# A change to a kernel

A Trainium2 kernel in Tile for eight cores. Each change is traced through the code before it is run; then its result is given, and at the end why.

## The inputs

From the reference program:

~~~python
kernel_name = 'mk_hybrid_d1_jaxref_r8_591ad9'
~~~

The reference program's inputs, by name, type and shape, before any split over the cores:

~~~text
L0_attn_a_hidden_states: bfloat16 [8, 512, 128]
L0_attn_a_ln_weight: bfloat16 [128]
L0_attn_a_ln_bias: bfloat16 [128]
L0_attn_a_k_weight: bfloat16 [512, 128]
L0_attn_a_q_weight: bfloat16 [512, 128]
L0_attn_a_bias: bfloat16 [128]
L0_attn_b_w_qkv: bfloat16 [384, 128]
L0_attn_b_w_out: bfloat16 [128, 128]
L0_ffn_gate_w: bfloat16 [128, 8]
L0_ffn_gate_b: bfloat16 [8]
L0_ffn_w1: bfloat16 [8, 128, 512]
L0_ffn_b1: bfloat16 [8, 512]
L0_ffn_w2: bfloat16 [8, 512, 128]
L0_ffn_b2: bfloat16 [8, 128]
L0_ffn_ws1: bfloat16 [128, 512]
L0_ffn_bs1: bfloat16 [512]
L0_ffn_ws2: bfloat16 [512, 128]
L0_ffn_bs2: bfloat16 [128]
~~~

## The kernel

This version passes the check below. Lines that stand in the diff are not repeated here, as marked.

~~~python
import contextlib
import math
import concourse.bass as bass
from concourse import mybir
F32 = mybir.dt.float32
F16 = mybir.dt.float16
BF16 = mybir.dt.bfloat16
U32 = mybir.dt.uint32
AF = mybir.ActivationFunctionType
OP = mybir.AluOpType
ET = mybir.EngineType
# ... lines 12 to 17 stand in the diff
    nc = tc.nc
    x_d = ins["L0_attn_a_hidden_states"]
    out_d = outs[0]
    with contextlib.ExitStack() as st:
# ... lines 22 to 28 stand in the diff
        st.enter_context(tc.manual_schedule(engines={ET.Activation, ET.PE, ET.SP}))
        def ctile(shape, dt, name):
            return cp.tile(shape, dt, name=name)
        def wtile(shape, dt, name):
            return wp.tile(shape, dt, name=name)
        x_nat = ctile([128, 4, 128], BF16, "x_nat")
        k_nat = ctile([128, 4, 128], BF16, "k_nat")
        q_sb = ctile([128, 4, 128], BF16, "q_sb")
        w1_sb = ctile([128, 9, 512], BF16, "w1_sb")
        w1b = ctile([128, 9, 512], BF16, "w1b")
        w1p = ctile([128, 9, 512], BF16, "w1p")
        w2_sb = ctile([128, 9, 4, 128], BF16, "w2_sb")
# ... lines 41 to 47 stand in the diff
        lnb = ctile([128, 128], BF16, "lnb")
# ... lines 49 to 56 stand in the diff
        ld(x_nat[:], x_d[:].rearrange("b (p n) h -> p (b n) h", n=4))
# ... lines 58 to 81 stand in the diff
        idh = ctile([128, 128], F16, "idh")
        idb = ctile([128, 128], BF16, "idb")
        iota8 = ctile([128, 8], F32, "iota8")
        bmask = ctile([128, 128], F32, "bmask")
# ... lines 86 to 92 stand in the diff
                                fill=0.0, base=0, pattern=[[-8, 16], [0, 8]], channel_multiplier=1)
        nc.gpsimd.affine_select(out=bm3, in_=bm3, compare_op=OP.is_ge, fill=0.0,
                                base=7, pattern=[[8, 16], [0, 8]], channel_multiplier=-1)
        def cbias(v, name):
            t = ctile([128, 1], F32, name)
            nc.vector.memset(t[:], v)
# ... lines 99 to 126 stand in the diff
            for i in range(n):
                nc.tensor.transpose(pt[:, i * 128:(i + 1) * 128], src[:, i, :], ident[:])
            o = wtile([128, n * 128], dt, tag)
            nc.vector.tensor_copy(o[:], pt[:])
# ... lines 131 to 443 stand in the diff
~~~

## The check

Each version is built for the chip and then run in the instruction-level simulator with its race detector on. The run must end, and the outputs must be finite and agree with the reference within bounds. A version can fail by a data race, a semaphore race, a deadlock, NaN or inf, wrong values, a read of memory that it has not written, or a refusal by the build. The simulator fills memory that was never written with NaN and refuses most reads of bytes that still belong to an earlier tile. Tile gives a tile its slot at its first write; tiles of one tag take their slots in the order in which the code first writes them, while other ready work may be reordered; a deadlock over slots is found when the kernel is built. The race detector takes semaphore waits and drains, with what follows from them, as order. Queue order serves between TensorE's matmuls and transposes, except in the row-tile case below; on another engine it does not order a compute instruction's write after an earlier compute instruction's read, whatever the distance. It also counts as data races, when nothing orders them, two engines on one PSUM bank and 32-partition quadrant, reads included; two matmuls from different row tiles of one tiling mode into one bank and quadrant; and two Pool instructions in which different Q7 cores both read or both write the same 16 partitions, the cores being counted from each operand's start partition. A wait on an engine's compute instruction covers its earlier compute instructions. Most reads of SBUF or PSUM bytes last written under another tensor's name are refused, padding included.

## Change 1, to the kernel above

~~~diff
--- before.py
+++ after.py
@@ -12,6 +12,8 @@
 PSUM = bass.MemoryType.PSUM
 EXPERTS = [8, 0, 1, 2, 3, 4, 5, 6, 7]
 QC = math.pi / 4 + 1e-6
+CH = [[0], [1, 2], [3]]
+NCH = len(CH)
 def input_shard_spec():
     return {"L0_attn_a_hidden_states": (("core_a", "core_b", "hbm"), None, None)}
 def kernel(tc, ins, outs):
@@ -22,7 +24,7 @@
         cp = st.enter_context(tc.tile_pool(name="const", bufs=1))
         wp = st.enter_context(tc.tile_pool(name="work", bufs=1))
         rp = st.enter_context(tc.tile_pool(name="rot", bufs=2))
-        hp = st.enter_context(tc.tile_pool(name="hrot", bufs=3))
+        hp = st.enter_context(tc.tile_pool(name="hrot", bufs=4))
         pmm = st.enter_context(tc.tile_pool(name="pmm", bufs=2, space=PSUM))
         py = st.enter_context(tc.tile_pool(name="py", bufs=2, space=PSUM))
         pmisc = st.enter_context(tc.tile_pool(name="pmisc", bufs=2, space=PSUM))
@@ -41,7 +43,7 @@
         b2_sb = ctile([9, 128], BF16, "b2_sb")
         gw_sb = ctile([128, 8], BF16, "gw_sb")
         gwb = ctile([128, 8], BF16, "gwb")
-        gwp = ctile([128, 8], F16, "gwp")
+        gwp = ctile([128, 8], BF16, "gwp")
         wqkv_nat = ctile([128, 3, 128], BF16, "wqkv_nat")
         wout_nat = ctile([128, 128], BF16, "wout_nat")
         lnw = ctile([128, 128], BF16, "lnw")
@@ -49,8 +51,6 @@
         ab = ctile([128, 128], BF16, "ab")
         ones32 = ctile([128, 128], F32, "ones32")
         nc.vector.memset(ones32[:], 1.0)
-        nc.gpsimd.memset(w1b[0:1, 8, :], 0.0)
-        nc.gpsimd.memset(gwb[0:1, :], 0.0)
         def row(d):
             return d.rearrange("(o h) -> o h", o=1)
         ld = nc.sync.dma_start
@@ -58,24 +58,25 @@
         nc.scalar.dma_start(k_nat[:], ins["L0_attn_a_k_weight"][:].rearrange("(p k) h -> p k h", k=4))
         ld(lnw[:], row(ins["L0_attn_a_ln_weight"][:]).broadcast_to([128, 128]))
         ld(lnb[:], row(ins["L0_attn_a_ln_bias"][:]).broadcast_to([128, 128]))
-        ld(gw_sb[1:128, :], ins["L0_ffn_gate_w"][1:128, :])
-        ld(gw_sb[0:1, :], row(ins["L0_ffn_gate_b"][:]))
-        ld(gwb[1:128, :], ins["L0_ffn_gate_w"][0:1, :].broadcast_to([127, 8]))
-        ld(w1_sb[1:128, 8, :], ins["L0_ffn_ws1"][1:128, :])
-        ld(w1_sb[0:1, 8, :], row(ins["L0_ffn_bs1"][:]))
-        ld(w1b[1:128, 8, :], ins["L0_ffn_ws1"][0:1, :].broadcast_to([127, 512]))
-        ld(q_sb[:], ins["L0_attn_a_q_weight"][:].rearrange("(p k) h -> p k h", k=4))
-        ld(ab[:], row(ins["L0_attn_a_bias"][:]).broadcast_to([128, 128]))
-        ld(w1_sb[0:1, 0:8, :], ins["L0_ffn_b1"][:].rearrange("(o e) h -> o e h", o=1))
+        ld(w1_sb[0:127, 8, :], ins["L0_ffn_ws1"][0:127, :])
+        ld(w1b[0:127, 8, :], ins["L0_ffn_ws1"][127:128, :].broadcast_to([127, 512]))
         for g in range(2):
             s = slice(4 * g, 4 * g + 4)
-            ld(w1_sb[1:128, s, :], ins["L0_ffn_w1"][s, 1:128, :].rearrange("e d h -> d e h"))
-            ld(w1b[1:128, s, :], ins["L0_ffn_w1"][s, 0, :].rearrange("(o e) h -> o e h", o=1).broadcast_to([127, 4, 512]))
+            ld(w1_sb[0:127, s, :], ins["L0_ffn_w1"][s, 0:127, :].rearrange("e d h -> d e h"))
+            ld(w1b[0:127, s, :], ins["L0_ffn_w1"][s, 127, :].rearrange("(o e) h -> o e h", o=1).broadcast_to([127, 4, 512]))
             if g == 0:
+                ld(q_sb[:], ins["L0_attn_a_q_weight"][:].rearrange("(p k) h -> p k h", k=4))
+                ld(ab[:], row(ins["L0_attn_a_bias"][:]).broadcast_to([128, 128]))
+                ld(w1p[127:128, 8, :], row(ins["L0_ffn_bs1"][:]))
+                ld(w1p[127:128, 0:8, :], ins["L0_ffn_b1"][:].rearrange("(o e) h -> o e h", o=1))
+                ld(gw_sb[0:127, :], ins["L0_ffn_gate_w"][0:127, :])
+                ld(gwb[0:127, :], ins["L0_ffn_gate_w"][127:128, :].broadcast_to([127, 8]))
+                ld(gwp[127:128, :], row(ins["L0_ffn_gate_b"][:]))
                 ld(w2_sb[:, 8], ins["L0_ffn_ws2"][:].rearrange("(k p) h -> p k h", p=128))
-                ld(b2_sb[0:8, :], ins["L0_ffn_b2"][:])
-                ld(b2_sb[8:9, :], row(ins["L0_ffn_bs2"][:]))
-            ld(w2_sb[:, s], ins["L0_ffn_w2"][s].rearrange("e (k p) h -> p e k h", p=128))
+        ld(w2_sb[:, 0:4], ins["L0_ffn_w2"][0:4].rearrange("e (k p) h -> p e k h", p=128))
+        ld(b2_sb[0:8, :], ins["L0_ffn_b2"][:])
+        ld(b2_sb[8:9, :], row(ins["L0_ffn_bs2"][:]))
+        ld(w2_sb[:, 4:8], ins["L0_ffn_w2"][4:8].rearrange("e (k p) h -> p e k h", p=128))
         ld(wqkv_nat[:], ins["L0_attn_b_w_qkv"][:].rearrange("(t p) d -> p t d", p=128))
         ld(wout_nat[:], ins["L0_attn_b_w_out"][:])
         id32 = ctile([128, 128], F32, "id32")
@@ -86,7 +87,7 @@
         nc.gpsimd.affine_select(out=id32[:], in_=ones32[:], compare_op=OP.is_equal, fill=0.0, base=0,
                                 pattern=[[-1, 128]], channel_multiplier=1)
         nc.vector.tensor_copy(idh[:], id32[:])
-        nc.gpsimd.memset(w1b[0:1, 0:8, :], 0.0)
+        nc.vector.tensor_copy(idb[:], id32[:])
         nc.gpsimd.iota(iota8[:], pattern=[[1, 8]], base=0, channel_multiplier=0, allow_small_or_imprecise_dtypes=True)
         bm3 = bmask[:].rearrange("p (h e) -> p h e", e=8)
         nc.gpsimd.affine_select(out=bm3, in_=ones32[:].rearrange("p (h e) -> p h e", e=8), compare_op=OP.is_ge,
@@ -99,28 +100,20 @@
             return t
         bias_rs = cbias(10.0 * math.log(2.0), "bias_rs")
         bias_e17 = cbias(1e-17, "bias_e17")
-        bias_q = cbias(QC, "bias_q")
         mhalf = ctile([128, 4], F32, "mhalf")
         nc.vector.memset(mhalf[:], -0.5)
-        H2 = [slice(0, 2), slice(2, 4)]
-        def rsqrt_ss(out, ss, floor, w, tag):
-            t = wtile([128, w], F32, tag + "t")
-            nc.vector.tensor_scalar(t[:], ss, floor, 2.0 ** 20, op0=OP.max, op1=OP.mult)
-            t2 = wtile([128, w], F32, tag + "u")
-            nc.scalar.activation(t2[:], t[:], AF.Ln)
-            nc.scalar.activation(out, t2[:], AF.Exp, bias=bias_rs[:], scale=-0.5)
-        def stats(src, tag):
-            stt = wtile([128, 2, 6], F32, tag + "st")
-            mv = wtile([128, 2, 2], F32, tag + "mv")
-            for n in range(2):
+        def stats(src, nt, tag):
+            stt = wtile([128, nt, 6], F32, tag + "st")
+            mv = wtile([128, nt, 2], F32, tag + "mv")
+            for n in range(nt):
                 nc.vector.bn_stats(stt[:, n, :], src[:, n, :])
                 nc.vector.bn_aggr(mv[:, n, :], stt[:, n, :])
             return mv
-        def rstd_pool(mv, tag):
-            v = wtile([128, 2], F32, tag + "ve")
+        def rstd_pool(mv, nt, tag):
+            v = wtile([128, nt], F32, tag + "ve")
             nc.vector.tensor_scalar(v[:], mv[:, :, 1], 1e-5, None, op0=OP.add)
-            r = wtile([128, 2], F32, tag + "rs")
-            nc.gpsimd.tensor_tensor(r[:], v[:], mhalf[:, 0:2], OP.pow)
+            r = wtile([128, nt], F32, tag + "rs")
+            nc.gpsimd.tensor_tensor(r[:], v[:], mhalf[:, 0:nt], OP.pow)
             return r
         def transposes(src, n, dt, ident, tag):
             pt = pmisc.tile([128, n * 128], dt, tag="misc", name=tag + "p")
@@ -131,313 +124,340 @@
             return o
         nc.scalar.preload_act_table_set("natural_log_exp_and_others")
         junk = rp.tile([128, 128], BF16, name="junk")
-        z = [None, None]
-        mv1 = [stats(x_nat[:, H2[h], :], f"l1{h}") for h in range(2)]
-        for h in range(2):
-            rl = wtile([128, 2], F32, f"l1rl{h}")
-            rs = wtile([128, 2], F32, f"l1rs{h}")
-            nc.scalar.activation(rl[:], mv1[h][:, :, 1], AF.Ln, bias=bias_e17[:])
-            nc.scalar.activation(rs[:], rl[:], AF.Exp, scale=-0.5)
-            xh = wtile([128, 2, 128], F16, f"xh{h}")
-            for n in range(2):
-                nc.vector.tensor_scalar(xh[:, n, :], x_nat[:, 2 * h + n, :], mv1[h][:, n, 0:1], rs[:, n:n + 1],
-                                        op0=OP.subtract, op1=OP.mult)
-            z[h] = wtile([128, 2, 128], F16, f"z{h}")
-            nc.vector.tensor_tensor(z[h][:], xh[:], lnw[:, None, :].broadcast_to([128, 2, 128]), OP.mult)
-            nc.vector.tensor_tensor(z[h][:], z[h][:], lnb[:, None, :].broadcast_to([128, 2, 128]), OP.add)
         kss = wtile([128, 4], F32, "kss")
-        for k in range(4):
-            nc.scalar.activation(junk[:], k_nat[:, k, :], AF.Square, accum_out=kss[:, k:k + 1])
+        rl = wtile([128, 4], F32, "rl")
+        rs0 = wtile([128, 4], F32, "rs0")
+        mv1 = [None] * 4
+        z = [None] * 4
+        zss = wtile([128, 4], F32, "zss")
+        zsm = wtile([128, 4], F32, "zsm")
+        zr = wtile([128, 4], F32, "zr")
+        for t in range(4):
+            mv1[t] = stats(x_nat[:, t:t + 1, :], 1, f"l1{t}")
+        for t in range(4):
+            nc.scalar.activation(rl[:, t:t + 1], mv1[t][:, 0, 1:2], AF.Ln, bias=bias_e17[:])
+            nc.scalar.activation(rs0[:, t:t + 1], rl[:, t:t + 1], AF.Exp, scale=-0.5)
+            nc.scalar.activation(junk[:], k_nat[:, t, :], AF.Square, accum_out=kss[:, t:t + 1])
+        krt = wtile([128, 4], F32, "krt")
+        nc.vector.tensor_scalar(krt[:], kss[:], 1e-24, 2.0 ** 20, op0=OP.max, op1=OP.mult)
         kr = wtile([128, 4], F32, "kr")
-        rsqrt_ss(kr[:], kss[:], 1e-24, 4, "kr")
+        nc.scalar.activation(krt[:], krt[:], AF.Ln)
+        nc.scalar.activation(kr[:], krt[:], AF.Exp, bias=bias_rs[:], scale=-0.5)
+        for t in range(4):
+            zt = wtile([128, 128], F16, f"zt{t}")
+            nc.vector.scalar_tensor_tensor(zt[:], x_nat[:, t, :], mv1[t][:, 0, 0:1], lnw[:], op0=OP.subtract, op1=OP.mult)
+            z[t] = wtile([128, 128], F16, f"z{t}")
+            nc.vector.scalar_tensor_tensor(z[t][:], zt[:], rs0[:, t:t + 1], lnb[:], op0=OP.mult, op1=OP.add)
+            zj = wtile([128, 128], BF16, f"zj{t}")
+            nc.vector.tensor_tensor_reduce(zj[:], z[t][:], z[t][:], 1.0, 0.0, OP.mult, OP.add, zss[:, t:t + 1])
+            nc.vector.tensor_scalar(zsm[:, t:t + 1], zss[:, t:t + 1], 1e-24, 2.0 ** 20, op0=OP.max, op1=OP.mult)
+            nc.scalar.activation(zsm[:, t:t + 1], zsm[:, t:t + 1], AF.Ln)
+            nc.scalar.activation(zr[:, t:t + 1], zsm[:, t:t + 1], AF.Exp, bias=bias_rs[:], scale=-0.5)
         kn = wtile([128, 4, 128], F16, "kn")
         for k in range(4):
             nc.vector.tensor_scalar(kn[:, k, :], k_nat[:, k, :], kr[:, k:k + 1], None, op0=OP.mult)
         kT = transposes(kn, 4, F16, idh, "kT")
-        qT = [None, None]
-        for h in range(2):
-            zss = wtile([128, 2], F32, f"zss{h}")
-            for n in range(2):
-                nc.scalar.activation(junk[:], z[h][:, n, :], AF.Square, accum_out=zss[:, n:n + 1])
-            zr = wtile([128, 2], F32, f"zr{h}")
-            rsqrt_ss(zr[:], zss[:], 1e-24, 2, f"zr{h}")
-            qn = wtile([128, 2, 128], F16, f"qn{h}")
-            for n in range(2):
-                nc.vector.tensor_scalar(qn[:, n, :], z[h][:, n, :], zr[:, n:n + 1], None, op0=OP.mult)
-            qT[h] = transposes(qn, 2, F16, idh, f"qT{h}")
         lds = []
-        for h in range(2):
-            ps = pmm.tile([128, 4, 256], F32, tag="mm1", name="ps")
+        for t in range(4):
+            qn = wtile([128, 1, 128], F16, f"qn{t}")
+            nc.vector.tensor_scalar(qn[:, 0, :], z[t][:], zr[:, t:t + 1], None, op0=OP.mult)
+            qT = transposes(qn, 1, F16, idh, f"qT{t}")
+            ps = pmm.tile([128, 4, 128], F32, tag="mm1", name="ps")
             for k in range(4):
-                nc.tensor.matmul(ps[:, k, :], lhsT=kT[:, k * 128:(k + 1) * 128], rhs=qT[h][:], start=True, stop=True)
-            s = rp.tile([128, 4, 256], F32, tag="s", name="s")
+                nc.tensor.matmul(ps[:, k, :], lhsT=kT[:, k * 128:(k + 1) * 128], rhs=qT[:], start=True, stop=True)
+            s = rp.tile([128, 4, 128], F32, tag="s", name="s")
             nc.vector.tensor_scalar(s[:], ps[:], 1.0 - 1e-6, -1.0 + 1e-6, op0=OP.min, op1=OP.max)
-            l1 = rp.tile([128, 4, 256], F16, tag="l1", name="l1")
-            l2 = rp.tile([128, 4, 256], F16, tag="l2", name="l2")
+            l1 = rp.tile([128, 4, 128], F16, tag="l1", name="l1")
+            l2 = rp.tile([128, 4, 128], F16, tag="l2", name="l2")
             nc.scalar.activation(l1[:], s[:], AF.Ln, bias=1.0, scale=1.0)
             nc.scalar.activation(l2[:], s[:], AF.Ln, bias=1.0, scale=-1.0)
-            ldt = rp.tile([128, 4, 256], F16, tag="ld", name="ld")
+            ldt = wtile([128, 4, 128], F16, f"ld{t}")
             nc.vector.tensor_tensor(ldt[:], l1[:], l2[:], OP.subtract)
             lds.append(ldt)
         nc.scalar.preload_act_table_set("sigmoid_and_others")
-        atans = []
-        for h in range(2):
-            t = rp.tile([128, 4, 256], F32, tag="t", name="t")
-            nc.scalar.activation(t[:], lds[h][:], AF.Tanh, scale=0.25)
-            a = rp.tile([128, 4, 256], F32, tag="a", name="a")
-            nc.scalar.activation(a[:], t[:], AF.Arctan)
-            atans.append(a)
+        atans = [wtile([128, 4, 128], F32, f"a{t}") for t in range(4)]
+        ths = [wtile([128, 4, 128], F32, f"th{t}") for t in range(4)]
+        def tanh(t):
+            nc.scalar.activation(ths[t][:], lds[t][:], AF.Tanh, scale=0.25)
+        def atan(t):
+            nc.scalar.activation(atans[t][:], ths[t][:], AF.Arctan)
+        tanh(0)
+        for t in range(1, 4):
+            tanh(t)
+            atan(t - 1)
+        atan(3)
         nc.scalar.preload_act_table_set("gelu_and_others")
-        nc.vector.tensor_tensor(gwp[:], gw_sb[:], gwb[:], OP.subtract)
-        for i, e in enumerate(EXPERTS):
-            eng = nc.vector if i in (0, 1, 3) else nc.gpsimd
-            eng.tensor_tensor(w1p[:, e, :], w1_sb[:, e, :], w1b[:, e, :], OP.subtract)
-        def attn_a_back(h):
-            a = atans[h]
-            y1 = rp.tile([128, 4, 256], F16, tag="y1", name="y1")
-            nc.vector.tensor_scalar(y1[:], a[:], QC, None, op0=OP.add)
-            y2 = rp.tile([128, 4, 256], F16, tag="y2", name="y2")
+        for e in EXPERTS:
+            nc.gpsimd.tensor_tensor(w1p[0:127, e, :], w1_sb[0:127, e, :], w1b[0:127, e, :], OP.subtract)
+        nc.vector.tensor_tensor(gwp[0:127, :], gw_sb[0:127, :], gwb[0:127, :], OP.subtract)
+        x1 = [wtile([128, len(c), 128], F32, f"x1_{i}") for i, c in enumerate(CH)]
+        x2 = [wtile([128, len(c), 128], F32, f"x2_{i}") for i, c in enumerate(CH)]
+        x3 = [wtile([128, len(c), 128], F32, f"x3_{i}") for i, c in enumerate(CH)]
+        mine = [wtile([128, len(c), 128], BF16, f"mine{i}") for i, c in enumerate(CH)]
+        xb = wtile([128, 4, 128], F32, "xb")
+        BT = [wtile([128, 4, 128], F16, f"BT{t}") for t in range(4)]
+        def ychain(t):
+            y1 = rp.tile([128, 4, 128], F16, tag="y1", name="y1")
+            nc.vector.tensor_scalar(y1[:], atans[t][:], QC, None, op0=OP.add)
+            y2 = rp.tile([128, 4, 128], F16, tag="y2", name="y2")
             nc.vector.tensor_tensor(y2[:], y1[:], y1[:], OP.mult)
             nc.vector.tensor_tensor(y2[:], y2[:], y2[:], OP.mult)
             nc.vector.tensor_tensor(y2[:], y2[:], y2[:], OP.mult)
-            BT = rp.tile([128, 4, 256], F16, tag="BT", name="BT")
-            nc.vector.tensor_tensor(BT[:], y2[:], y1[:], OP.mult)
-            yield
-            px = py.tile([128, 2, 128], F32, tag="y", name="px")
-            for n in range(2):
-                for k in range(4):
-                    nc.tensor.matmul(px[:, n, :], lhsT=BT[:, k, n * 128:(n + 1) * 128], rhs=q_sb[:, k, :],
-                                     start=(k == 0), stop=(k == 3))
-            yield
-            xss = wtile([128, 2], F32, f"xss{h}")
-            for n in range(2):
+            nc.vector.tensor_tensor(BT[t][:], y2[:], y1[:], OP.mult)
+        def mm_px(px, t):
+            for k in range(4):
+                nc.tensor.matmul(px, lhsT=BT[t][:, k, :], rhs=q_sb[:, k, :], start=(k == 0), stop=(k == 3))
+        def attn_a_back(c):
+            tiles = CH[c]
+            nt = len(tiles)
+            px = py.tile([128, nt, 128], F32, tag="y", name="px")
+            for n, t in enumerate(tiles):
+                mm_px(px[:, n, :], t)
+                yield
+            xss = wtile([128, nt], F32, f"xss{c}")
+            for n in range(nt):
                 nc.scalar.activation(junk[:], px[:, n, :], AF.Square, accum_out=xss[:, n:n + 1])
-            xsm = wtile([128, 2], F32, f"xsm{h}")
+            xsm = wtile([128, nt], F32, f"xsm{c}")
             nc.vector.tensor_scalar(xsm[:], xss[:], 1e-24 * (math.pi / 2) ** 18, None, op0=OP.max)
-            xr = wtile([128, 2], F32, f"xr{h}")
-            nc.gpsimd.tensor_tensor(xr[:], xsm[:], mhalf[:, 0:2], OP.pow)
-            x1 = wtile([128, 2, 128], F32, f"x1{h}")
-            for n in range(2):
-                nc.vector.scalar_tensor_tensor(x1[:, n, :], px[:, n, :], xr[:, n:n + 1], xb[:, 2 * h + n, :],
+            xr = wtile([128, nt], F32, f"xr{c}")
+            nc.gpsimd.tensor_tensor(xr[:], xsm[:], mhalf[:, 0:nt], OP.pow)
+            for n, t in enumerate(tiles):
+                nc.vector.scalar_tensor_tensor(x1[c][:, n, :], px[:, n, :], xr[:, n:n + 1], xb[:, t, :],
                                                op0=OP.mult, op1=OP.add)
-            res["x1", h] = x1
-            yield
-        xb = wtile([128, 4, 128], F32, "xb")
-        nc.vector.tensor_tensor(xb[:], x_nat[:], ab[:, None, :].broadcast_to([128, 4, 128]), OP.add)
+            yield
+        xn = [wtile([128, len(c), 128], BF16, f"xnf{i}") for i, c in enumerate(CH)]
+        comb = [wtile([128, len(c), 16], F16, f"comb{i}") for i, c in enumerate(CH)]
+        for i in range(NCH):
+            nc.vector.memset(xn[i][:, :, 127:128], 1.0)
+            nc.vector.memset(comb[i][:], 0.0)
+            nc.vector.memset(comb[i][:, :, 8:9], 1.0)
         res = {}
-        xn = [wtile([128, 2, 128], F16, f"xnf{h}") for h in range(2)]
-        comb = [wtile([128, 2, 16], F16, f"comb{h}") for h in range(2)]
-        for h in range(2):
-            nc.vector.memset(xn[h][:, :, 0:1], 1.0)
-            nc.vector.memset(comb[h][:], 0.0)
-            nc.vector.memset(comb[h][:, :, 8:9], 1.0)
-        def ffn_pre(xin, h, tag):
-            mv = stats(xin, tag)
-            rs = rstd_pool(mv, tag)
-            for n in range(2):
-                nc.vector.tensor_scalar(xn[h][:, n, 1:128], xin[:, n, 1:128], mv[:, n, 0:1], rs[:, n:n + 1],
+        def ffn_pre(xin, c, tag, slack=0):
+            nt = len(CH[c])
+            mv = stats(xin, nt, tag)
+            rs = rstd_pool(mv, nt, tag)
+            for n in range(nt):
+                nc.vector.tensor_scalar(xn[c][:, n, 0:127], xin[:, n, 0:127], mv[:, n, 0:1], rs[:, n:n + 1],
                                         op0=OP.subtract, op1=OP.mult)
-            yield
-            xT = transposes(xn[h], 2, F16, idh, tag + "xT")
-            yield
-            pl = pmisc.tile([128, 2, 8], F32, tag="misc", name="pl")
-            for n in range(2):
+            for _ in range(slack):
+                yield
+            xT = transposes(xn[c], nt, BF16, idb, tag + "xT")
+            res[tag] = dict(xT=xT)
+            yield
+            pl = pmisc.tile([128, nt, 8], F32, tag="misc", name="pl")
+            for n in range(nt):
                 nc.tensor.matmul(pl[:, n, :], lhsT=xT[:, n * 128:(n + 1) * 128], rhs=gwp[:], start=True, stop=True)
-            m8 = wtile([128, 2, 8], F32, tag + "m8")
-            i8 = wtile([128, 2, 8], U32, tag + "i8")
-            for n in range(2):
+            m8 = wtile([128, nt, 8], F32, tag + "m8")
+            i8 = wtile([128, nt, 8], U32, tag + "i8")
+            for n in range(nt):
                 nc.vector.max(m8[:, n, :], pl[:, n, :])
-            for n in range(2):
+            for n in range(nt):
                 nc.vector.max_index(i8[:, n, :], m8[:, n, :], pl[:, n, :])
-            d = wtile([128, 2], F32, tag + "d")
+            d = wtile([128, nt], F32, tag + "d")
             nc.vector.tensor_tensor(d[:], m8[:, :, 0], m8[:, :, 1], OP.subtract)
-            i8f = wtile([128, 2, 2], F32, tag + "i8f")
+            i8f = wtile([128, nt, 2], F32, tag + "i8f")
             nc.vector.tensor_copy(i8f[:], i8[:, :, 0:2])
-            eq = wtile([128, 2, 2, 8], F32, tag + "eq")
+            eq = wtile([128, 2, nt, 8], F32, tag + "eq")
             for j in range(2):
-                nc.vector.tensor_tensor(eq[:, j], iota8[:, None, :].broadcast_to([128, 2, 8]),
-                                        i8f[:, :, j:j + 1].broadcast_to([128, 2, 8]), OP.is_equal)
-            res[tag] = dict(xT=xT, d=d, eq=eq)
-            yield
-        def ffn_gate(h, tag):
+                nc.vector.tensor_tensor(eq[:, j], iota8[:, None, :].broadcast_to([128, nt, 8]),
+                                        i8f[:, :, j:j + 1].broadcast_to([128, nt, 8]), OP.is_equal)
+            res[tag].update(d=d, eq=eq)
+            yield
+        def ffn_gate(c, tag):
+            nt = len(CH[c])
             r = res[tag]
-            th = wtile([128, 2], F32, tag + "th")
+            th = wtile([128, nt], F32, tag + "th")
             nc.scalar.activation(th[:], r["d"][:], AF.Tanh, scale=0.5)
-            g = wtile([128, 2, 2], F32, tag + "g")
-            cm = wtile([128, 2, 8], F32, tag + "cm")
+            g = wtile([128, 2, nt], F32, tag + "g")
+            cm = wtile([128, nt, 8], F32, tag + "cm")
             nc.vector.tensor_scalar(g[:, 0], th[:], 0.5, 0.5, op0=OP.mult, op1=OP.add)
             nc.vector.tensor_scalar(g[:, 1], th[:], -0.5, 0.5, op0=OP.mult, op1=OP.add)
             eq = r["eq"]
-            nc.vector.tensor_tensor(eq[:], eq[:], g[:, :, :, None].broadcast_to([128, 2, 2, 8]), OP.mult)
+            nc.vector.tensor_tensor(eq[:], eq[:], g[:, :, :, None].broadcast_to([128, 2, nt, 8]), OP.mult)
             nc.vector.tensor_tensor(cm[:], eq[:, 0], eq[:, 1], OP.add)
-            nc.vector.tensor_copy(comb[h][:, :, 0:8], cm[:])
+            nc.vector.tensor_copy(comb[c][:, :, 0:8], cm[:])
             r["cm"] = cm
-        def ffn_bias(h, tag, acc):
-            pc = pmisc.tile([16, 256], F16, tag="misc", name="pc")
-            for m in range(2):
-                nc.tensor.transpose(pc[:, m * 128:(m + 1) * 128], comb[h][:, m, :], idh[:])
-            cT = wtile([16, 256], F16, tag + "cT")
+        def ffn_bias(c, tag, acc):
+            nt = len(CH[c])
+            pc = pmisc.tile([16, nt * 128], F16, tag="misc", name="pc")
+            for m in range(nt):
+                nc.tensor.transpose(pc[:, m * 128:(m + 1) * 128], comb[c][:, m, :], idh[:])
+            cT = wtile([16, nt * 128], F16, tag + "cT")
             nc.vector.tensor_copy(cT[:], pc[:])
-            pb = pmisc.tile([128, 2, 128], F32, tag="misc", name="pb")
-            for n in range(2):
+            pb = pmisc.tile([128, nt, 128], F32, tag="misc", name="pb")
+            for n in range(nt):
                 nc.tensor.matmul(pb[:, n, :], lhsT=cT[0:9, n * 128:(n + 1) * 128], rhs=b2_sb[:], start=True, stop=True)
             nc.vector.tensor_tensor(acc[:], pb[:], acc[:], OP.add)
-        def ffn(xin, h, tag, bg, dst):
-            r = res[tag]
-            xT = r["xT"]
-            acc = wtile([128, 2, 128], F32, tag + "acc")
+        def ffn(xins, pre, accs, dsts, bgs, on_done=None):
+            units = [(c, i) for c in range(NCH) for i in range(9)]
             hTs = {}
-            def mm1(i):
+            def mm1(u):
+                c, i = units[u]
+                w = 128 * len(CH[c])
+                xT = res[pre + str(c)]["xT"]
+                ph = pmm.tile([128, 4, w], F32, tag="mm1", name="ph")
+                for k in range(4):
+                    nc.tensor.matmul(ph[:, k, :], lhsT=w1p[:, EXPERTS[i], k * 128:(k + 1) * 128], rhs=xT[:],
+                                     start=True, stop=True)
+                hT = hp.tile([128, 4, w], BF16, tag="hT", name="hT")
+                nc.scalar.activation(hT[:], ph[:], AF.Gelu)
+                hTs[u] = hT
+            def mm2(u):
+                c, i = units[u]
+                nt = len(CH[c])
                 e = EXPERTS[i]
-                ph = pmm.tile([128, 4, 256], F32, tag="mm1", name="ph")
-                for k in range(4):
-                    nc.tensor.matmul(ph[:, k, :], lhsT=w1p[:, e, k * 128:(k + 1) * 128], rhs=xT[:], start=True, stop=True)
-                hT = hp.tile([128, 4, 256], BF16, tag="hT", name="hT")
-                nc.scalar.activation(hT[:], ph[:], AF.Gelu)
-                hTs[i] = hT
-            def mm2(i):
-                e = EXPERTS[i]
-                hT = hTs.pop(i)
-                yp = py.tile([128, 2, 128], F32, tag="y", name="yp")
-                for n in range(2):
+                hT = hTs.pop(u)
+                yp = py.tile([128, nt, 128], F32, tag="y", name="yp")
+                for n in range(nt):
                     for k in range(4):
                         nc.tensor.matmul(yp[:, n, :], lhsT=hT[:, k, n * 128:(n + 1) * 128], rhs=w2_sb[:, e, k, :],
                                          start=(k == 0), stop=(k == 3))
                 if i == 0:
-                    nc.vector.tensor_tensor(acc[:], yp[:], xin[:], OP.add)
+                    nc.vector.tensor_tensor(accs[c][:], yp[:], xins[c][:], OP.add)
                     return
-                o = dst if (i == 8 and dst is not None) else acc
-                for n in range(2):
-                    nc.vector.scalar_tensor_tensor(o[:, n, :], yp[:, n, :], r["cm"][:, n, e:e + 1], acc[:, n, :],
-                                                   op0=OP.mult, op1=OP.add)
-            mm1(0)
-            for i in range(1, 9):
-                mm1(i)
-                if i == 1:
-                    ffn_gate(h, tag)
-                mm2(i - 1)
-                if i == 3:
-                    ffn_bias(h, tag, acc)
-                next(bg, None)
-            mm2(8)
-            for _ in bg:
+                o = dsts[c] if i == 8 else accs[c]
+                for n in range(nt):
+                    nc.vector.scalar_tensor_tensor(o[:, n, :], yp[:, n, :], res[pre + str(c)]["cm"][:, n, e:e + 1],
+                                                   accs[c][:, n, :], op0=OP.mult, op1=OP.add)
+                if i == 8 and on_done:
+                    on_done(c)
+            bgs = [[s, g] for s, g in bgs]
+            N = len(units)
+            for u in range(N + 2):
+                if u < N:
+                    mm1(u)
+                    if units[u][1] == 1:
+                        ffn_gate(units[u][0], pre + str(units[u][0]))
+                if u >= 2:
+                    mm2(u - 2)
+                    c, i = units[u - 2]
+                    if i == 2:
+                        ffn_bias(c, pre + str(c), accs[c])
+                for b in bgs:
+                    if u >= b[0]:
+                        next(b[1], None)
+            for b in bgs:
+                for _ in b[1]:
+                    pass
+        def run(g):
+            for _ in g:
                 pass
-            return acc
-        def chain(*gens):
-            for g in gens:
-                yield from g
-        nc.vector.tensor_copy(idb[:], id32[:])
-        for _ in attn_a_back(0):
-            pass
-        for _ in ffn_pre(res["x1", 0], 0, "f10"):
-            pass
+        ychain(0)
+        back = [attn_a_back(c) for c in range(NCH)]
+        next(back[0])
+        next(back[0])
+        nc.vector.tensor_tensor(xb[:], x_nat[:], ab[:, None, :].broadcast_to([128, 4, 128]), OP.add)
+        ychain(1)
+        pre0 = ffn_pre(x1[0], 0, "f10")
+        next(pre0)
+        run(pre0)
+        ychain(2)
+        ychain(3)
         def bg_b():
-            yield from attn_a_back(1)
-            yield from ffn_pre(res["x1", 1], 1, "f11")
-        x2 = [None, None]
-        x2[0] = ffn(res["x1", 0], 0, "f10", bg_b(), None)
-        wqkvT = [None]
-        woutT = [None]
-        pre = {}
-        vx = [wtile([128, 2, 136], BF16, f"vx{h}") for h in range(2)]
-        for h in range(2):
-            nc.vector.memset(vx[h][:, :, 128:136], 1.0)
-        def qkv(h, evac):
-            mv = stats(x2[h], f"l3{h}")
-            rs = rstd_pool(mv, f"l3{h}")
-            xn3 = wtile([128, 2, 128], F16, f"xn3{h}")
-            for n in range(2):
-                nc.vector.tensor_scalar(xn3[:, n, :], x2[h][:, n, :], mv[:, n, 0:1], rs[:, n:n + 1],
+            yield from back[1]
+            yield from ffn_pre(x1[1], 1, "f11", slack=2)
+        def bg_c():
+            yield from back[2]
+            yield from ffn_pre(x1[2], 2, "f12", slack=2)
+        wT = {}
+        vx = wtile([128, 4, 256], BF16, "vx")
+        nc.vector.memset(vx[:, :, 128:256], 1.0)
+        kpre = wtile([128, 3, 128], BF16, "kpre")
+        qpre = wtile([128, 384], BF16, "qpre")
+        pre_c = {}
+        def qkv(c, evac, slack=0):
+            t0 = CH[c][0]
+            nt = len(CH[c])
+            mv = stats(x2[c], nt, f"l3{c}")
+            rs = rstd_pool(mv, nt, f"l3{c}")
+            xn3 = wtile([128, nt, 128], BF16, f"xn3{c}")
+            for n in range(nt):
+                nc.vector.tensor_scalar(xn3[:, n, :], x2[c][:, n, :], mv[:, n, 0:1], rs[:, n:n + 1],
                                         op0=OP.subtract, op1=OP.mult)
-            yield
-            x3T = transposes(xn3, 2, F16, idh, f"x3T{h}")
-            yield
-            pq = pmisc.tile([128, 256], F32, tag="misc", name="pq")
-            nc.tensor.matmul(pq[:], lhsT=wqkvT[0][:, 0:128], rhs=x3T[:], start=True, stop=True)
-            pkv = pmisc.tile([128, 2, 256], F32, tag="misc", name="pkv")
-            for n in range(2):
-                nc.tensor.matmul(pkv[:, n, :], lhsT=x3T[:, n * 128:(n + 1) * 128], rhs=wqkvT[0][:, 128:384],
+            for _ in range(slack):
+                yield
+            x3T = transposes(xn3, nt, BF16, idb, f"x3T{c}")
+            yield
+            pkv = pmisc.tile([128, nt, 256], F32, tag="misc", name="pkv")
+            for n in range(nt):
+                nc.tensor.matmul(pkv[:, n, :], lhsT=x3T[:, n * 128:(n + 1) * 128], rhs=wT["qkv"][:, 128:384],
                                  start=True, stop=True)
-            nc.vector.tensor_copy(vx[h][:, :, 0:128], pkv[:, :, 128:256])
-            kp, qp = pkv[:, :, 0:128], pq[:]
+            pq = pmisc.tile([128, nt * 128], F32, tag="misc", name="pq")
+            nc.tensor.matmul(pq[:], lhsT=wT["qkv"][:, 0:128], rhs=x3T[:], start=True, stop=True)
+            pre_c[c] = (pkv[:, :, 0:128], pq[:])
             if evac:
-                ks = wtile([128, 2, 128], BF16, f"kpre{h}")
-                nc.vector.tensor_copy(ks[:], kp)
-                qs = wtile([128, 256], BF16, f"qpre{h}")
-                nc.vector.tensor_copy(qs[:], qp)
-                kp, qp = ks[:], qs[:]
-            pre[h] = (kp, qp)
-            yield
-        def bg_c():
-            wqkvT[0] = transposes(wqkv_nat, 3, BF16, idb, "wqkvT")
-            yield
-            woutT[0] = transposes(wout_nat[:].rearrange("p (o h) -> p o h", o=1), 1, BF16, idb, "woutT")
-            yield
-            yield from qkv(0, True)
-        x2[1] = ffn(res["x1", 1], 1, "f11", bg_c(), None)
+                nc.vector.tensor_copy(kpre[:, t0:t0 + nt, :], pkv[:, :, 0:128])
+                nc.vector.tensor_copy(qpre[:, t0 * 128:(t0 + nt) * 128], pq[:])
+            nc.vector.tensor_copy(vx[:, t0:t0 + nt, 0:128], pkv[:, :, 128:256])
+            yield
+        def bg_w():
+            wT["qkv"] = transposes(wqkv_nat, 3, BF16, idb, "wqkvT")
+            yield
+            wT["out"] = transposes(wout_nat[:].rearrange("p (o h) -> p o h", o=1), 1, BF16, idb, "woutT")
+            yield
+        ffn(x1, "f1", x2, x2, [(0, bg_b()), (9, bg_c()), (7, bg_w()), (11, qkv(0, True, 2)), (20, qkv(1, True, 4))])
         nc.scalar.preload_act_table_set("natural_log_exp_and_others")
-        kf, qf = [None, None], [None, None]
-        def fmap(src, shape, name):
+        kf = wtile([128, 4, 128], BF16, "kf")
+        qf = wtile([128, 512], BF16, "qf")
+        def fmap(src, out, shape, name):
             e = wtile(shape, BF16, name + "e")
             nc.scalar.activation(e[:], src, AF.Exp)
             nc.vector.tensor_scalar(e[:], e[:], 1.0, None, op0=OP.min)
-            f = wtile(shape, BF16, name)
-            nc.vector.scalar_tensor_tensor(f[:], src, 0.0, e[:], op0=OP.max, op1=OP.add)
-            return f
-        kf[0] = fmap(pre[0][0], [128, 2, 128], "kf0")
-        qf[0] = fmap(pre[0][1], [128, 256], "qf0")
-        for _ in qkv(1, False):
-            pass
-        kf[1] = fmap(pre[1][0], [128, 2, 128], "kf1")
-        pk = py.tile([128, 136], F32, tag="y", name="pk")
-        for h in range(2):
-            for n in range(2):
-                nc.tensor.matmul(pk[:], lhsT=kf[h][:, n, :], rhs=vx[h][:, n, :], start=(h + n == 0), stop=(h + n == 2))
-        qf[1] = fmap(pre[1][1], [128, 256], "qf1")
-        ksum = wtile([128, 1], F32, "ksum")
-        nc.vector.tensor_copy(ksum[:], pk[:, 128:129])
-        ksm = wtile([128, 128], BF16, "ksm")
-        nc.vector.tensor_scalar(ksm[:], bmask[:], ksum[:], None, op0=OP.mult)
-        kvm = wtile([128, 128], BF16, "kvm")
-        nc.vector.tensor_tensor(kvm[:], pk[:, 0:128], bmask[:], OP.mult)
-        rN = [None, None]
-        pO = [None, None]
-        for h in range(2):
+            nc.vector.scalar_tensor_tensor(out, src, 0.0, e[:], op0=OP.max, op1=OP.add)
+        fmap(kpre[:], kf[:, 0:3, :], [128, 3, 128], "k012")
+        q3 = qkv(2, False)
+        run(q3)
+        fmap(qpre[:], qf[:, 0:384], [128, 384], "q012")
+        fmap(pre_c[2][0], kf[:, 3:4, :], [128, 1, 128], "k3")
+        pk = py.tile([128, 2, 128], F32, tag="y", name="pk")
+        for t in range(4):
+            nc.tensor.matmul(pk[:], lhsT=kf[:, t, :], rhs=vx[:, t, :], start=(t == 0), stop=(t == 3))
+        fmap(pre_c[2][1], qf[:, 384:512], [128, 128], "q3")
+        kvm = wtile([128, 2, 128], BF16, "kvm")
+        nc.vector.tensor_tensor(kvm[:], pk[:], bmask[:, None, :].broadcast_to([128, 2, 128]), OP.mult)
+        norm = {}
+        for lo, hi in ((0, 128), (128, 512)):
+            w = hi - lo
             pn = pmm.tile([128, 2, 512], F32, tag="mm1", name="pn")
-            nc.tensor.matmul(pn[:, 0, 0:256], lhsT=ksm[:], rhs=qf[h][:], start=True, stop=True)
-            nc.tensor.matmul(pn[:, 1, 0:256], lhsT=kvm[:], rhs=qf[h][:], start=True, stop=True)
-            r = wtile([128, 256], F32, f"rN{h}")
-            nc.vector.tensor_scalar(r[:], pn[:, 0, 0:256], 1e-6, None, op0=OP.max)
+            nc.tensor.matmul(pn[:, 1, 0:w], lhsT=kvm[:, 1, :], rhs=qf[:, lo:hi], start=True, stop=True)
+            nc.tensor.matmul(pn[:, 0, 0:w], lhsT=kvm[:, 0, :], rhs=qf[:, lo:hi], start=True, stop=True)
+            r = wtile([128, w], F32, f"rN{lo}")
+            nc.vector.tensor_scalar(r[:], pn[:, 1, 0:w], 1e-6, None, op0=OP.max)
             nc.scalar.activation(r[:], r[:], AF.Ln)
             nc.scalar.activation(r[:], r[:], AF.Exp, scale=-1.0)
-            rN[h], pO[h] = r, pn
+            oT = wtile([128, w], BF16, f"oT{lo}")
+            nc.vector.tensor_tensor(oT[:], pn[:, 0, 0:w], r[:], OP.mult)
+            for j in range(w // 128):
+                norm[lo // 128 + j] = oT[:, j * 128:(j + 1) * 128]
         nc.scalar.preload_act_table_set("gelu_and_others")
-        def attn_out(h):
-            oT = wtile([128, 256], BF16, f"oT{h}")
-            nc.vector.tensor_tensor(oT[:], pO[h][:, 1, 0:256], rN[h][:], OP.mult)
-            pz = py.tile([128, 2, 128], F32, tag="y", name="pz")
-            for n in range(2):
-                nc.tensor.matmul(pz[:, n, :], lhsT=oT[:, n * 128:(n + 1) * 128], rhs=woutT[0][:], start=True, stop=True)
-            x3 = wtile([128, 2, 128], F32, f"x3{h}")
-            nc.vector.tensor_tensor(x3[:], pz[:], x2[h][:], OP.add)
-            res["x3", h] = x3
+        def attn_out(c):
+            nt = len(CH[c])
+            pz = py.tile([128, nt, 128], F32, tag="y", name="pz")
+            for n, t in enumerate(CH[c]):
+                nc.tensor.matmul(pz[:, n, :], lhsT=norm[t], rhs=wT["out"][:], start=True, stop=True)
+            nc.vector.tensor_tensor(x3[c][:], pz[:], x2[c][:], OP.add)
         attn_out(0)
-        for _ in ffn_pre(res["x3", 0], 0, "f20"):
-            pass
-        attn_out(1)
-        mine = [wtile([128, 2, 128], BF16, f"mine{h}") for h in range(2)]
-        every = [wtile([128, 8, 256], BF16, f"every{h}") for h in range(2)]
+        run(ffn_pre(x3[0], 0, "f20"))
+        def bg_d():
+            attn_out(1)
+            yield
+            yield from ffn_pre(x3[1], 1, "f21", slack=2)
+        def bg_e():
+            attn_out(2)
+            yield
+            yield from ffn_pre(x3[2], 2, "f22", slack=2)
+        every = [wtile([128, 8, len(c) * 128], BF16, f"every{i}") for i, c in enumerate(CH)]
         grp = [list(range(8))]
-        ffn(res["x3", 0], 0, "f20", ffn_pre(res["x3", 1], 1, "f21"), mine[0])
-        with tc.collective(replica_groups=grp, shared_outs=[every[0][:], every[1][:]], sems=2) as cc:
-            def send(h):
-                cc.remote_dma_broadcast_einops(every[h][:], mine[h][:].rearrange("p n h -> p (n h)"),
-                                               remote_sem=cc.sems[h], repeat="R p f -> S p R f")
-            send(0)
-            cc.wait_inc(cc.sems[0], 16, acquire=[every[0][:]])
-            od = out_d[:].rearrange("r (p n) h -> p r n h", n=4)
-            nc.sync.dma_start(od[:, :, 0:2, :], every[0][:].rearrange("p r (n h) -> p r n h", n=2))
-            ffn(res["x3", 1], 1, "f21", iter(()), mine[1])
-            send(1)
-            cc.wait_inc(cc.sems[1], 16, acquire=[every[1][:]])
-            nc.sync.dma_start(od[:, :, 2:4, :], every[1][:].rearrange("p r (n h) -> p r n h", n=2))
+        od = out_d[:].rearrange("r (p n) h -> p r n h", n=4)
+        with tc.collective(replica_groups=grp, shared_outs=[e[:] for e in every], sems=NCH) as cc:
+            def send(c):
+                cc.remote_dma_broadcast_einops(every[c][:], mine[c][:].rearrange("p n h -> p (n h)"),
+                                               remote_sem=cc.sems[c], repeat="R p f -> S p R f")
+            def finish(c):
+                cc.wait_inc(cc.sems[c], 16, acquire=[every[c][:]])
+                nc.sync.dma_start(od[:, :, CH[c][0]:CH[c][-1] + 1, :],
+                                  every[c][:].rearrange("p r (n h) -> p r n h", h=128))
+            def done(c):
+                send(c)
+                finish(c)
+            ffn(x3, "f2", x3, mine, [(0, bg_d()), (5, bg_e())], on_done=done)
~~~

### Trace

1. The hunks in order.
 - Constants: `CH = [[0], [1, 2], [3]]`, `NCH` = 3.
 - Pools: `hrot` goes from 3 to 4 bufs.
 - `gwp` becomes BF16, and the row-0 memsets of `w1b` and `gwb` go.
 - Loads: rows 0:127 of `w1_sb`, `w1b`, `gw_sb` and `gwb`; biases go straight into row 127 of `w1p` and `gwp`.
 - `idb` is copied earlier, and the `w1b` memset goes.
 - Helpers: `rsqrt_ss`, `bias_q` and `H2` go; `stats` and `rstd_pool` take `nt`.
 - Front: per-tile `z`, `qn`, `ps`, `l1`, `l2`, `ld`, with `tensor_tensor_reduce` for the sum of squares.
 - Arctan stage: per-tile `ths`, `atans`.
 - `attn_a_back` becomes a generator per chunk; the writer of `xb` moves.
 - `ffn` runs 27 units with mm2 two behind mm1 and several background generators.
 - qkv, attention and output: `vx`, `kpre`, `qpre`, `kf`, `qf`, `pk`, `pn` are rebuilt for three chunks; the collective has three semaphores.

2. PSUM space. `ph` at w = 256 is 4·256·4 = 4096 bytes, two banks; two bufs make four. `py` tiles reach 2·128·4 = 1024 bytes, one bank each, two in all. `pmisc`: `pkv` at nt = 2 is 2·256·4 = 2048 bytes, one bank, two in all. The sum is 4 + 2 + 2 = 8 banks. `pn` [128, 2, 512] F32 is 4096 bytes, and its second product of w = 384 is 1536 bytes in one bank. It fits.

3. Row 127. Is every byte of `w1p` and `gwp` written before a matmul reads it? `ld(w1p[127:128, 8, :], ...)` and `ld(w1p[127:128, 0:8, :], ...)` cover row 127 of all nine experts. The loop `for e in EXPERTS` on gpsimd covers rows 0:127, reading `w1_sb[0:127]` and `w1b[0:127]`, which index 8 and both `g` trips load. `gwp` has the same split. `xn[i][:, :, 127:128]` is set to 1.0, so transposed row 127 is ones and picks the bias. A normalised row sums to zero, so subtracting weight row 127 replaces feature 127. The algebra mirrors the old row 0 form. Closed.

4. Front, tile 0. `stats(x_nat[:, 0:1, :], 1, "l10")` gives `mv1[0]` [128, 1, 2]. `rs0[:, 0:1]` is written before `z[0]` reads it. `tensor_tensor_reduce` writes `zss[:, 0:1]` in F32, then `zsm`, then `zr`. `qn` [128, 1, 128] fits `transposes(qn, 1, ...)`. `ps` is [128, 4, 128], exactly one bank, each `k` on its own 128 columns with start and stop set. The tail trip, tile 3, has the same shapes. `ld{t}` and `th{t}` have distinct names, so all four live at once. The operands of `tensor_tensor_reduce` are SBUF tiles from partition 0; its argument order cannot be checked from the printed lines.

5. `attn_a_back` and `xb`. The former code had `nc.vector.tensor_tensor(xb[:], x_nat[:], ...)` at the level of the body, before any call of `attn_a_back`. The new code leaves only `xb = wtile([128, 4, 128], F32, "xb")` there, which allocates and writes nothing. Does the moved write still precede every read?

6. The generator by hand for `back[0]`, c = 0, `tiles = [0]`, nt = 1. First `next(back[0])`: `px` is allocated, n = 0, t = 0, `mm_px(px[:, 0, :], 0)`, then the `yield` inside the loop. Second `next(back[0])`: the loop has no further tile and ends; `xss`, `xsm` and `xr` are issued; then `nc.vector.scalar_tensor_tensor(x1[c][:, n, :], px[:, n, :], xr[:, n:n + 1], xb[:, t, :], ...)` is issued with t = 0; then the final `yield`. No yield lies between the squares and this read, because both of the old ones were removed.

7. The call site reads `ychain(0)`, the list of generators, `next(back[0])`, `next(back[0])`, and only then `nc.vector.tensor_tensor(xb[:], x_nat[:], ab[:, None, :]...)`. So the code issues the read of `xb[:, 0, :]` before the sole write of `xb`. Could the scheduler move the write up? Vector is not among the manual engines, but the dependence is taken in the order of the code: read first, write after, a write-after-read. It forbids the write from preceding. Could another line fill `xb`? No other printed line names it as an output, and the left-out lines come before its allocation in the new body, or were not part of it. The read of `xb[:, 0, :]` therefore has no writer: the tile has no slot yet, or holds NaN or another tile's bytes.

8. Remaining chunks: `back[1]` and `back[2]` are advanced inside `ffn`, after the `xb` write, so their reads are sound. Only tile 0 is affected.

9. Slots of tag `y`. `bg_b` starts at u = 0: `px` of chunk 1 is written at u = 0 and 1 and consumed at u = 2, beside `yp` of unit 0. Two slots suffice. `bg_c` from u = 9: `px` written at u = 9, consumed at u = 10 after `yp` of unit 8. Closed. Tag `hT`: units u, u-1 and u-2 are live at once, three of four slots.

10. First use of `res["f11"]`: `bg_b` yields three times from `back[1]` at u = 0 to 2, then `ffn_pre` slack at u = 3 and 4, transposes at 5, the gate at 6. `mm1` of chunk 1 begins at u = 9. `bg_c` at u = 9: two yields, slack at 11 and 12, transposes at 13, the gate at 14, before u = 18. Closed. `bg_w` at u = 7 and 8 fills `wT` before qkv; chunk 0 finishes with `mm2(8)` at u = 10, and qkv(0) starts at u = 11. Chunk 1 finishes at u = 19 and qkv(1) starts at 20.

11. qkv tail. `qkv(2, False)` leaves `pkv` and `pq` in the two `misc` slots until `fmap` has read both; no other `misc` tile is written meanwhile. `kpre` covers tiles 0 to 2 from chunks 0 and 1. `pk` accumulates four matmuls of 256 columns over `vx[:, t, :]`, columns 128:256 set to 1.0. The norm slices are 128 and 384 wide, giving `norm[0]` to `norm[3]`. Closed.

12. Weighing. One fault is certain on every schedule: `x1[0]` reads `xb` before its first write. The forecast is a refused read of memory that was never written, met when that vector instruction is traced or simulated. If such a read were let through, NaN would spread to the outputs, which is later and less likely to be what is reported.

Verdict before the run: it reads memory that it has not written, or goes out of bounds (chance of passing: 3 in 100).

### Result

The version read memory that it had not written, or went out of bounds.

~~~text
concourse.bass_interp.WorkerFailure: Worker process crashed during simulation: 1 (exit code 1), 2 (exit code 1), 3 (exit code 1), 4 (exit code 1), 5 (exit code 1), 6 (exit code 1), 7 (exit code 1), 8 (exit code 1)
Worker 1 raised RuntimeError: Attempt to read data for sbuf tensor xb_381 (id: 106) accessed memory that's uninitialized
(The other workers' errors are in this exception's `raised`, and on stderr.)
~~~

## Why change 1 failed

Another version passed the same check. Against the failing version:

~~~diff
--- before.py
+++ after.py
@@ -343,10 +343,10 @@
             for _ in g:
                 pass
         ychain(0)
+        nc.vector.tensor_tensor(xb[:], x_nat[:], ab[:, None, :].broadcast_to([128, 4, 128]), OP.add)
         back = [attn_a_back(c) for c in range(NCH)]
         next(back[0])
         next(back[0])
-        nc.vector.tensor_tensor(xb[:], x_nat[:], ab[:, None, :].broadcast_to([128, 4, 128]), OP.add)
         ychain(1)
         pre0 = ffn_pre(x1[0], 0, "f10")
         next(pre0)
~~~

The message names `xb_381`: a read of an SBUF tensor whose bytes were not yet written. The diff moved the only printed write, `nc.vector.tensor_tensor(xb[:], x_nat[:], ab[:, None, :]...)`, from the body level ahead of any `attn_a_back` call to a place after two `next(back[0])`. No yield lies between the squares and the final sum, in the old generator or in the new one. With `CH[0] = [0]`, the first `next` stops at the yield after `mm_px`; the second leaves the loop and issues `nc.vector.scalar_tensor_tensor(x1[c][:, n, :], px[:, n, :], xr[:, n:n + 1], xb[:, t, :], ...)` with t = 0. That read therefore precedes the write in code order. Tile tracks dependencies in that order, so the later write becomes a write after a read and cannot supply the value.

The deciding rule, that never-written bytes may as a rule not be read, comes from the check and the message. The repair puts the `xb` write right after `ychain(0)`, before `back[0]` advances: the read then waits on it as a true dependency, which is a cure.

A chip would be harmed too: the code itself adds whatever those bytes held into `x1[0]`, the residual of tile 0, in place of input plus bias.

The trace in hindsight. Step 7 decided it, with step 6 running the generator by hand to find that the second `next` reaches the read. False: step 6, "because both of the old ones were removed". The old generator had no yield between the squares and the read of `xb`; its yields stood after `BT`, after the matmuls and at the end. Step 10's "transposes at 5, the gate at 6" holds where the gate means its logits. `back[1]` has three yields (u = 0, 1, 2), slack takes u = 3 and 4, transposes u = 5, and at u = 6 the gate logits and `eq`; `ffn_gate` itself runs in `ffn` at unit i = 1, so u = 10 for chunk 1. The conclusion that `xT` exists before u = 9 stands. Step 4 left the argument order of `tensor_tensor_reduce` open; the version that passes keeps that call, which settles it for the simulator. Step 7's remark on left-out lines was needless: every marked line stands in the diff, and no other line there writes `xb`.

To carry over. When work is turned into generators and a write moves past `next()` calls, count which yields remain and find which `next` reaches each read; the write must be issued before it, since Tile orders by code order.
